# A change to a kernel

A Trainium2 kernel in raw Bass. Each change is traced through the code before it is run; then its result is given, and at the end why.

## The inputs

From the reference program:

~~~python
kernel_name = 'mk_vit_tower_d1_tok_img512_r4_b901d8'
~~~

The reference program's inputs, by name, type and shape:

~~~text
x: float32 [4, 3, 224, 224]
L0_tok_W: float32 [128, 48]
L0_tok_b: float32 [128]
L0_tok_cls: float32 [1, 1, 128]
L0_attn_Wq: float32 [128, 128]
L0_attn_bq: float32 [128]
L0_attn_Wk: float32 [128, 128]
L0_attn_bk: float32 [128]
L0_attn_Wv: float32 [128, 128]
L0_attn_bv: float32 [128]
L0_attn_Wa: float32 [1, 128]
L0_attn_ba: float32 [1]
L0_attn_Wb: float32 [1, 128]
L0_attn_bb: float32 [1]
L0_attn_cwq: float32 [128, 1, 4]
L0_attn_cbq: float32 [128]
L0_attn_cwk: float32 [128, 1, 4]
L0_attn_cbk: float32 [128]
L0_attn_cwv: float32 [128, 1, 4]
L0_attn_cbv: float32 [128]
L0_attn_norm_w: float32 [128]
L0_attn_Wg: float32 [128, 128]
L0_attn_bg: float32 [128]
L0_attn_Wo: float32 [128, 128]
L0_attn_bo: float32 [128]
L0_ffn_gfc1_w: float32 [128, 128]
L0_ffn_gfc1_b: float32 [128]
L0_ffn_gfc2_w: float32 [8, 128]
L0_ffn_gfc2_b: float32 [8]
L0_ffn_W1: float32 [512, 128]
L0_ffn_b1: float32 [512]
L0_ffn_W2: float32 [128, 512]
L0_ffn_b2: float32 [128]
L0_ffn_ln_g: float32 [128]
L0_ffn_ln_b: float32 [128]
L0_ffn_tv_W1: float32 [8, 512, 128]
L0_ffn_tv_b1: float32 [8, 512]
L0_ffn_tv_W2: float32 [8, 128, 512]
L0_ffn_tv_b2: float32 [8, 128]
L0_ffn_tv_ln_g: float32 [8, 128]
L0_ffn_tv_ln_b: float32 [8, 128]
~~~

## The kernel

This version passes the check below. Parts that the changes do not touch are left out, as marked.

~~~python
import concourse.bass as bass
from concourse import mybir
from contextlib import ExitStack
F32 = mybir.dt.float32
ALU = mybir.AluOpType
ACT = mybir.ActivationFunctionType
AX = mybir.AxisListType
NB = 4
IMG, PATCH = 224, 4
GRID = IMG // PATCH
TOK = GRID * GRID + 1
D = 128
C = 128
STEPS = -(-TOK // C)
# ... lines 15 to 20 stand in the diff
SUB = 32
SUBS = D // SUB
# ... lines 23 to 28 left out
GROUPS = STEPS // GROUP
UNITS = NB * GROUPS + 1
assert GROUP == NB and STEPS == GROUPS * GROUP + 1
def need(engine, semaphore, value):
    if not isinstance(value, int) or value > 0:
        engine.wait_ge(semaphore, value)
def apart(engine):
    engine.nop(nofuse=True)
def vit_tower(nc, x, tok_WT, tok_b, tok_cls, projections, biases, taps_kvq, norm_w, WoT, bo, gfc1_wT, gfc1_b, gfc2_wT, gfc2_b, W1, b1, W2, b2, ln_g, ln_b,
              tv_W1, tv_b1, tv_W2, tv_b2, tv_ln_g, tv_ln_b, out):
    ctx = ExitStack()
    with ctx:
        def sb(name, shape, dt=F32):
            return ctx.enter_context(nc.sbuf_tensor(name, shape, dt))
# ... lines 43 to 54 left out
        We = sb("We", [D, D])
        SA = sb("SA", [D, 516])
        SB = sb("SB", [D, 512])
# ... lines 58 to 61 left out
        h1buf = sb("h1buf", [D, NB, STEPS, C])
        hn_dram = nc.dram_tensor("hn_kept", (NB, D, STEPS, C), F32).ap()
# ... lines 64 to 70 stand in the diff
            offset[0] += n
            t = work[:, at:at + n]
            if len(shape) == 2:
                return t.rearrange("p (a c) -> p a c", a=shape[0])
            if len(shape) == 3:
                return t.rearrange("p (a b c) -> p a b c", a=shape[0], b=shape[1])
# ... lines 77 to 83 stand in the diff
        kvg = [tile(NB * 3 * D, NB, 3 * D) for _ in range(3)]
        kT = [tile(NB * D, NB, D) for _ in range(2)]
        qT = [tile(NB * D, NB, D) for _ in range(2)]
        decay_g = tile(NB * C + 2 * NB)
        decay = decay_g[:, 0:NB * C].rearrange("p (b c) -> p b c", b=NB)
        glast = decay_g[0:1, NB * C:NB * C + 2 * NB]
        cdecay = tile(NB * C, NB, C)
        Bm = [tile(NB * C, NB, C) for _ in range(2)]
        Pm = [tile(NB * C, NB, C) for _ in range(2)]
# ... lines 93 to 101 left out
        X = [tile(NB * C, NB, C) for _ in range(2)]
# ... lines 103 to 121 left out
        logit = sb("logit", [D, 8])
# ... lines 123 to 145 left out
        bank = [ctx.enter_context(nc.psum_tensor(f"bank{i}", [D, 512], F32)) for i in range(8)]
        blk_ps, X_ps = bank[0][:, 0:256], bank[0][:, 256:512]
        def by4(t):
            return t[:, :].rearrange("p (b c) -> p b c", b=NB)
# ... lines 150 to 157 left out
        Wc = pro[:, 1664:1664 + D]
        wmean = pro[:, 1792:1793]
        wsum = pro[:, 1794:1795]
# ... lines 161 to 167 left out
        selA = pro[0:TAPS, 4800:4800 + D]
        selB = pro[0:TAPS, 4930:4930 + D]
# ... lines 170 to 173 left out
        xt_in = [sem("xt_in0"), sem("xt_in1")]
# ... lines 175 to 179 left out
        zeroed = sem("zeroed")
        con = sem("con")
        taps_ps = sem("taps_ps")
        taps_kept = sem("taps_kept")
        Wc_ready = sem("Wc_ready")
        WcT_ps = sem("WcT_ps")
        WcT_ready = sem("WcT_ready")
# ... lines 187 to 190 left out
        pro_dve = sem("pro_dve")
# ... lines 192 to 195 left out
        h0_ps = sem("h0_ps")
# ... lines 197 to 199 left out
        var1e_ready = sem("var1e_ready")
        rstd1_ready = sem("rstd1_ready")
        r_out = sem("r_out")
        r_row_ps = sem("r_row_ps")
        r_row_ready = sem("r_row_ready")
        rrows_set = sem("rrows_set")
        rrows_in = sem("rrows_in")
        hist_ready = sem("hist_ready")
        xs_ready = sem("xs_ready")
        xs_shifted = sem("xs_shifted")
        kvg_ps = sem("kvg_ps")
        kvg_ready = sem("kvg_ready")
        logit_ready = sem("logit_ready")
        expo_ready = sem("expo_ready")
# ... lines 214 to 221 left out
        decay_ready = sem("decay_ready")
# ... lines 223 to 235 left out
        B_ready = sem("B_ready")
        P_ready = sem("P_ready")
        qrows_ps = sem("qrows_ps")
        ssq_ready = sem("ssq_ready")
# ... lines 240 to 269 left out
        og_ready = sem("og_ready")
        ogT_ps = sem("ogT_ps")
        ogT_ready = sem("ogT_ready")
# ... lines 273 to 282 left out
        relu_ready = sem("relu_ready")
# ... lines 284 to 287 left out
        def on(j, lag):
            return not isinstance(j, int) or 0 <= j + lag < STEPS
        first, last = -2, STEPS + 1
        WARM = 8
        def iterations(body):
            for j in range(first, last + 1):
                body(j, j % 2)
        LE, LF, LI, LC, LH = 2, 1, 0, -1, -2
        TV_FROM = 2
        block = ctx.enter_context(nc.Block())
        def row1(v):
            return v.rearrange("(a n) -> a n", a=1)
# ... lines 300 to 307 stand in the diff
        later_sp = [(nat[:, 0, :], WoT[:, :]), (nw_col, col1(norm_w))]
        later_act = [(nat[:, 1, :], gfc1_wT[:, :]), (gfc1_bc[:, :], col1(gfc1_b))]
        W_IN = 16 * (len(later_sp) + len(later_act))
        ffn = make_ffn(nc, ctx, sb, sem, work, locals())
        @block.sync
        def _(sp):
# ... lines 314 to 318 left out
            sp.dma_start(bo_rows[:, :], bo.partition_broadcast(D)).then_inc(bo_in, 16)
# ... lines 320 to 322 left out
            def body(j, par):
# ... lines 324 to 330 stand in the diff
                    s = j + LH
                    sp.wait_ge(hn_ready, s + 1)
                    sp.dma_start(hn_dram[:, :, bass.ds(s, 1), :].rearrange("b p s c -> p b (s c)"), hn).then_inc(hn_out, 16)
# ... lines 334 to 346 stand in the diff
                    sp.dma_start(hnT_dram[:, :, bass.ds(s, 1), :].rearrange("b p s c -> p b (s c)"), hnT).then_inc(hnT_out, 16)
                if on(j, LF):
                    s = j + LF
# ... lines 350 to 354 left out
                    sp.dma_start(g_raw[s % 2][:, 0:NB], g_dram[s, 0:NB * C].rearrange("(b t) -> t b", b=NB), allow_slow_non_contiguous=True).then_inc(g_in[s % 2], 16)
                    sp.dma_start(g_raw[s % 2][:, NB:3 * NB], g_dram[s, NB * C:NB * C + 2 * NB].partition_broadcast(D)).then_inc(g_in[s % 2], 16)
            iterations(body)
# ... lines 358 to 367 stand in the diff
            nc.scalar.activation(gate_sums[:, 0, :], ones[:, 0:NB], ACT.Silu)
            act.wait_ge(taps_ps, 1)
            for t, i in ((cwA, 0), (cwB, 4), (cbs, 2)):
                ins = nc.scalar.copy(t, bank[i][:, 0:384])
            ins.then_inc(taps_kept, 1)
            act.wait_ge(gate_ps, 1)
# ... lines 374 to 401 stand in the diff
                    act.wait_ge(gs_ready, s + 1)
                    need(act, o_ready, s)
# ... lines 404 to 413 stand in the diff
                    ins.then_inc(ssk_ready, 1)
                    act.wait_ge(q_ps, s + 1)
                    need(act, qm_ps, s - 1)
                    nc.scalar.activation(qT[p], by4(bank[4]), ACT.Silu).then_inc(qT_ready, 1)
                if on(j, LE):
                    s = j + LE
                    act.wait_ge(r_row_ps, s + 1)
# ... lines 421 to 427 stand in the diff
                    need(act, qn2_ready, s)
                    for b in range(NB):
                        ins = nc.scalar.activation(sq_q[:, b, :], by4(bank[1])[:, b, :], ACT.Square, accum_out=ssq[:, b:b + 1])
                    ins.then_inc(ssq_ready, 1)
                    act.wait_ge(kT_ps, s + 1)
                    nc.scalar.copy(kT[p], by4(bank[3])).then_inc(kT_ready, 1)
# ... lines 434 to 440 left out
                if on(j, LH):
# ... lines 442 to 445 left out
                    nc.scalar.copy(hnT, by4(bank[6])).then_inc(hnT_ready, 1)
                if on(j, LI):
                    s = j + LI
                    act.wait_ge(Y5ps_done, s + 1)
                    nc.scalar.copy(Y[32:64, :, 0:32], by32(bank[1])[32:64]).then_inc(Y5_ready, 1)
# ... lines 451 to 454 left out
                if on(j, LF):
                    s = j + LF
                    act.wait_ge(decay_ready, s + 1)
                    act.wait_ge(cneg_ready, s + 1)
                    need(act, P_ready, s)
# ... lines 460 to 463 left out
                if on(j, LE):
                    s = j + LE
# ... lines 466 to 472 stand in the diff
                    nc.scalar.copy(X[par][0:64, :, 64:128], by64(X_ps)[0:64]).then_inc(X6_ready, 1)
                if on(j, LC):
# ... lines 475 to 477 left out
                    nc.scalar.copy(ogT, by4(bank[7])).then_inc(ogT_ready, 1)
                if on(j, LH):
# ... lines 480 to 485 left out
                    ins.then_inc(relu_ready, 1)
# ... lines 487 to 489 left out
        def _(pool):
# ... lines 491 to 496 left out
            nc.gpsimd.affine_select(out=ident[:, :], in_=ones[:, :], pattern=[[-1, D]], compare_op=ALU.is_equal,
                                    fill=0.0, base=0, channel_multiplier=1).then_inc(con, 1)
            pool.wait_ge(con, 1)
            nc.gpsimd.affine_select(out=not_first[:, :], in_=ones[:, 0:NB], pattern=[[0, NB]], compare_op=ALU.is_gt,
                                    fill=0.0, base=0, channel_multiplier=1)
# ... lines 502 to 508 stand in the diff
                nc.gpsimd.affine_select(out=t[:, 64:128], in_=ones[0:TAPS, 0:64], pattern=[[0, 64]],
                                        compare_op=ALU.is_equal, fill=0.0, base=-high, channel_multiplier=1)
# ... lines 511 to 517 stand in the diff
                for i, k in enumerate(MASKED):
                    m = 1 << k
                    n = D // (2 * m)
                    v = masks[:, i, :].rearrange("p (n m) -> p n m", m=m)
                    nc.gpsimd.affine_select(out=v, in_=v, pattern=[[-2 * m, n], [0, m]], compare_op=ALU.is_ge,
                                            fill=0.0, base=-m, channel_multiplier=1).then_inc(con, 1)
                pool.wait_ge(con, 2 + len(MASKED))
                for i, k in enumerate(MASKED):
# ... lines 526 to 528 left out
                    nc.gpsimd.affine_select(out=v, in_=v, pattern=[[2 * m, n], [0, m]], compare_op=ALU.is_ge,
                                            fill=0.0, base=2 * m - 1, channel_multiplier=-1).then_inc(con, 1)
            def body(j, par):
                p = 1 - par
                if on(j, LE):
# ... lines 534 to 545 stand in the diff
                    need(pool, rstd2_ready, s)
                    apart(pool)
                    nc.gpsimd.tensor_scalar(var2e[:, :], mv2[:, :, 1], EPS, None, ALU.add).then_inc(var2e_ready, 1)
# ... lines 549 to 551 left out
                if on(j, LE):
# ... lines 553 to 556 left out
                    nc.gpsimd.tensor_scalar(var1e[:, :], mv1[:, :, 1], EPS, None, ALU.add).then_inc(var1e_ready, 1)
# ... lines 558 to 560 left out
                if on(j, LF):
                    s = j + LF
                    pool.wait_ge(logit_ready, s + 1)
                    need(pool, expo1_ready, s)
                    nc.gpsimd.tensor_tensor(expo[:, :], euler[:, :], logit[:, :], ALU.pow).then_inc(expo_ready, 1)
# ... lines 566 to 590 left out
        def _(dve):
            nc.vector.memset(We[:, :], 0.0).then_inc(We_zero, 1)
            ffn["vector_early"](dve)
            nc.vector.memset(Wc, 0.0)
            nc.vector.memset(WcT, 0.0)
            nc.vector.memset(SA[64:128, 256:386], 0.0)
            nc.vector.memset(xs[0], 0.0)
            nc.vector.memset(xs[1], 0.0)
            for t in X:
                nc.vector.memset(t, 0.0)
            nc.vector.memset(Y, 0.0)
            nc.vector.memset(state, 0.0).then_inc(zeroed, 1)
# ... lines 603 to 617 stand in the diff
                kv, q = bank[5][:, 0:256], bank[5][:, 256:384]
                nc.vector.tensor_tensor(SA[:, 0:256], cwA[:, 0:256], kv, ALU.mult).then_inc(pro_dve, 1)
                nc.vector.tensor_tensor(SA[:, 386:514], cwA[:, 256:384], q, ALU.mult).then_inc(pro_dve, 1)
                dve.wait_ge(pro_dve, 3)
                nc.vector.tensor_tensor(SA[:, 0:256], cbs[:, 0:256], SA[:, 0:256], ALU.add)
                nc.vector.tensor_tensor(SB[:, 0:256], cwB[:, 0:256], kv, ALU.mult)
                dve.wait_ge(pro_dve, 4)
                nc.vector.tensor_tensor(SA[:, 386:514], cbs[:, 256:384], SA[:, 386:514], ALU.add)
                nc.vector.tensor_tensor(SB[:, 384:512], cwB[:, 256:384], q, ALU.mult).then_inc(folded, 1)
            def output_weights():
                dve.wait_ge(con, 2)
                nc.vector.tensor_reduce(ident32[:, :], ident[:, :].rearrange("p (r c) -> p c r", r=SUBS), AX.X, ALU.add).then_inc(pro_dve, 1)
# ... lines 630 to 632 left out
                dve.wait_ge(pro_dve, 5)
                for t in Xd:
                    nc.vector.tensor_copy(t, ident32[:, :].unsqueeze(1).broadcast_to([D, NB, SUB]))
            def sub_masks():
                dve.wait_ge(con, 2 + 2 * len(MASKED))
                nc.vector.memset(masks32[:, :, :], 0.0).then_inc(masks32_zero, 1)
                dve.wait_ge(masks32_zero, 1)
                for i, k in enumerate(MASKED):
                    m = 1 << k
                    nc.vector.tensor_reduce(masks32[:, i, :].rearrange("p (n h m) -> p n h m", h=2, m=m)[:, :, 0, :],
                                            masks[:, i, :].rearrange("p (r n m) -> p n m r", r=SUBS, m=m), AX.X, ALU.add).then_inc(masks32_set, 1)
                dve.wait_ge(masks32_set, len(MASKED))
            def body(j, par):
                p = 1 - par
                def new_blocks(k):
# ... lines 648 to 658 left out
                    else:
                        nc.vector.tensor_tensor(newblk[k], by32(blk_ps), masks32[:, MASKED.index(k), :].unsqueeze(1).broadcast_to([D, NB, SUB]),
                                                ALU.mult).then_inc(blk_ready, 1)
                def grow(k):
# ... lines 663 to 666 left out
                    nc.vector.tensor_tensor(Xd[par], by32(X_ps), Xd[par], ALU.add).then_inc(X_ready, 1)
                    dve.wait_ge(X_ready, 5 * s + k + 1)
                    nc.vector.transpose(Yd[par].rearrange("p b c -> p (b c)"), Xd[par].rearrange("p b c -> p (b c)")).then_inc(Y_ready, 1)
                if on(j, LH):
# ... lines 671 to 674 left out
                    nc.vector.tensor_tensor(h, by4(bank[6]), h, ALU.add).then_inc(h1_ready, 1)
# ... lines 676 to 686 left out
                if on(j, LI):
# ... lines 688 to 690 left out
                    nc.vector.tensor_tensor(gs[par][:, :], g_raw[par][:, 0:NB], g_raw[par][:, 2 * NB:3 * NB], ALU.mult).then_inc(gs_ready, 1)
                grow(1)
                if on(j, LH):
# ... lines 694 to 703 left out
                    apart(dve)
                    for b in range(NB):
                        ins = nc.vector.bn_aggr(mv2[:, b, :], stats2[:, b, :])
                    ins.then_inc(mv2_ready, 1)
# ... lines 708 to 714 stand in the diff
                if j == first:
                    center_weights()
                if on(j, LE):
                    s = j + LE
                    def keep_h0():
# ... lines 720 to 722 left out
                        nc.vector.tensor_tensor(h, by4(bank[1]), bo_rows[:, :].unsqueeze(1).broadcast_to([D, NB, D]), ALU.add).then_inc(h0_kept, 1)
                    dve.wait_ge(h0_ps, s + 1)
# ... lines 725 to 753 left out
                if on(j, LF):
                    s = j + LF
                    dve.wait_ge(expo_ready, s + 1)
                    need(dve, ab_ready, s)
                    nc.vector.tensor_scalar(expo1[:, :], expo[:, :], 1.0, None, ALU.add).then_inc(expo1_ready, 1)
# ... lines 759 to 763 left out
                    nc.vector.tensor_tensor(ab0[:, :], ab[:, 0:NB], not_first[:, :], ALU.mult).then_inc(ab0_ready, 1)
# ... lines 765 to 772 left out
                if on(j, LI):
# ... lines 774 to 776 left out
                    nc.vector.tensor_scalar(vmean[:, :], vsum[:, :], 1.0 / D, None, ALU.mult).then_inc(vmean_ready, 1)
# ... lines 778 to 780 left out
                    for b in range(NB):
                        ins = nc.vector.tensor_scalar(vt[par][:, b, :], kvg[s % 3][:, b, D:2 * D], vmean[:, b:b + 1], knorm[:, b:b + 1],
                                                      ALU.subtract, ALU.mult)
                    ins.then_inc(vt_ready, 1)
                grow(4)
                if on(j, LC):
# ... lines 787 to 789 left out
                    need(dve, og_ready, NB * s)
                    need(dve, so2_ready, s)
# ... lines 792 to 798 stand in the diff
                    need(dve, knorm_ready, s)
# ... lines 800 to 804 left out
                    nc.vector.scalar_tensor_tensor(cneg[:, :], rk2[:, :], -1.0, ab[:, 4:8], ALU.mult, ALU.mult).then_inc(cneg_ready, 1)
                new_blocks(5)
                if on(j, LF):
# ... lines 808 to 811 left out
                    nc.vector.tensor_tensor_scan(decay.rearrange("p b c -> p (b c)"), bank[2][:, :],
                                                 ident4[:, :, :].rearrange("p b c -> p (b c)"), 0.0, ALU.mult, ALU.add).then_inc(decay_ready, 1)
                    dve.wait_ge(decay_ready, s + 1)
                    nc.vector.tensor_copy(glast[:, NB:2 * NB], ab[0:1, 0:NB])
                    nc.vector.tensor_tensor(glast[:, 0:NB], decay[0:1, :, C - 1], ab[0:1, 0:NB], ALU.mult).then_inc(glast_ready, 1)
                if on(j, LC):
# ... lines 818 to 820 left out
                    nc.vector.scalar_tensor_tensor(ovar[:, :], so2[:, :], 1.0 / D, qn2e[p][:, :], ALU.mult, ALU.add).then_inc(ovar_ready, 1)
                if j == first:
                    sub_masks()
                if on(j, LE):
                    s = j + LE
                    dve.wait_ge(rrows_in, 32 * (s + 1))
# ... lines 827 to 833 stand in the diff
                    dve.wait_ge(dm_ps, s + 1)
                    for b in range(NB):
                        ins = nc.vector.scalar_tensor_tensor(state[:, b, :], state[:, b, :], g_raw[p][:, NB + b:NB + b + 1], by4(bank[5])[:, b, :],
                                                             ALU.mult, ALU.add)
                    ins.then_inc(state_ready, 1)
                new_blocks(6)
# ... lines 840 to 846 stand in the diff
                                                             ALU.mult, ALU.mult).then_inc(og_ready, 1)
                if on(j, LF):
                    s = j + LF
# ... lines 850 to 852 left out
                    nc.vector.tensor_tensor(Bm[p], by4(bank[4]), cdecay, ALU.mult).then_inc(B_ready, 1)
                    dve.wait_ge(B_ready, s + 1)
# ... lines 855 to 860 left out
                    nc.vector.tensor_tensor(Xd[p][:, :, 1:SUB:2], Xd[p][:, :, 1:SUB:2], pairs, ALU.add).then_inc(X_ready, 1)
                    dve.wait_ge(X_ready, 5 * s + 1)
                    nc.vector.transpose(Yd[p].rearrange("p b c -> p (b c)"), Xd[p].rearrange("p b c -> p (b c)")).then_inc(Y_ready, 1)
                if on(j, LF):
# ... lines 865 to 867 left out
                    nc.vector.tensor_tensor(Pm[p], by4(bank[3]), cdecay, ALU.mult).then_inc(P_ready, 1)
                    dve.wait_ge(ssq_ready, s + 1)
                    need(dve, ovar_ready, s - 1)
                    nc.vector.tensor_scalar(qn2e[p][:, :], ssq[:, :], 1e-24, EPS, ALU.max, ALU.mult).then_inc(qn2_ready, 1)
# ... lines 872 to 874 left out
        def _(pe):
# ... lines 876 to 880 left out
            pe.wait_ge(con, 2)
# ... lines 882 to 886 left out
            def fold_weights():
                pe.wait_ge(zeroed, 1)
                pe.wait_ge(Wc_ready, 1)
                tr(bank[3][:, 0:D], Wc, ident[:, :]).then_inc(WcT_ps, 1)
                pe.wait_ge(WcT_ready, 1)
                pe.wait_ge(proj_in, 16 * len(projection))
                for to, at, n in ((0, 0, 256), (256, 384, 128)):
                    mm(bank[5][:, to:to + n], WcT, rhs_all[:, at:at + n], start=True, stop=False)
                    ins = mm(bank[5][:, to:to + n], onehot2, bias_row[:, at:at + n], start=False, stop=True)
                ins.then_inc(fold_ps, 1)
                for to, at, n in ((0, 256, 128), (128, 512, 2)):
                    mm(bank[6][:, to:to + n], WcT, rhs_all[:, at:at + n], start=True, stop=False)
                    ins = mm(bank[6][:, to:to + n], onehot2, bias_row[:, at:at + n], start=False, stop=True)
                ins.then_inc(gate_ps, 1)
            def body(j, par):
                p = 1 - par
                F_, I_, C_, H_, E_ = on(j, LF), on(j, LI), on(j, LC), on(j, LH), on(j, LE)
                s1, s0, c, h, e = j + LF, j + LI, j + LC, j + LH, j + LE
                def level_blocks(k):
                    if not I_:
                        return
                    if k <= 5:
                        pe.wait_ge(Y_ready, 5 * s0 + k)
                    else:
                        pe.wait_ge(Yd_kept, s0 + 1)
                        pe.wait_ge(Y5_ready, s0 + 1)
                        if E_:
                            pe.wait_ge(r_row_ready, e + 1)
                        if C_:
                            need(pe, ogT_ready, c)
                    need(pe, blk_ready, 6 * s0 + k - 1)
                    if k == 1:
                        need(pe, X6_ready, s0)
                    apart(pe)
                    for b in range(NB):
                        if k < 5:
                            for r in range(SUBS):
                                ins = mm(by32(blk_ps)[sub(r), b], Bm[par][sub(r), b, sub(r)], Yd[par][sub(r), b, :], start=True, stop=True)
                        elif k == 5:
                            for r in (0, 64):
                                ins = mm(by32(blk_ps)[r + 32:r + 64, b], Bm[par][r:r + 32, b, r + 32:r + 64],
                                         Yd[par][r:r + 32, b, :], start=True, stop=True)
                        else:
                            ins = mm(by64(bank[7])[64:128, b], Bm[par][0:64, b, 64:128], Y[0:64, b, :], start=True, stop=True)
                    ins.then_inc(blk_ps_done, 1)
                def level_update(k):
                    if not I_:
                        return
                    pe.wait_ge(blk_ready, 6 * s0 + k)
                    if k == 6:
                        pe.wait_ge(X5_ready, s0 + 1)
                        pe.wait_ge(Xd_kept, s0 + 1)
                    apart(pe)
                    if k == 5:
                        if F_:
                            pe.wait_ge(ssq_ready, s1 + 1)
                            apart(pe)
                        for b in range(NB):
                            ins = mm(by32(bank[1])[32:64, b], Xd[par][32:64, b, :], N5[32:64, b, :], start=True, stop=True)
                        ins.then_inc(Y5ps_done, 1)
                    for b in range(NB):
                        if k < 5:
                            for r in range(SUBS):
                                ins = mm(by32(X_ps)[sub(r), b], newblk[k][sub(r), b, :], Xd[par][sub(r), b, :], start=True, stop=True)
                        elif k == 5:
                            for r in (0, 64):
                                ins = mm(by32(X_ps)[r:r + 32, b], N5[r + 32:r + 64, b, :],
                                         Xd[par][r + 32:r + 64, b, :], start=True, stop=True)
# ... lines 955 to 964 stand in the diff
                        ins = mm(by4(bank[5])[:, b, :], kT[p][:, b, :], state[:, b, :], start=True, stop=True)
                    ins.then_inc(km_ps, 1)
                if H_:
                    pe.wait_ge(ogT_ready, h + 1)
                    need(pe, hnT_ready, h)
                    need(pe, o_ready, h + 1)
                    for b in range(NB):
# ... lines 972 to 1019 stand in the diff
                    pe.wait_ge(rstd1_ready, e + 1)
                    need(pe, ogT_ready, c)
                    tr(bank[7][0:NB, 0:C], rstd1[:, :], ident[:, :]).then_inc(r_row_ps, 1)
                level_blocks(4)
                if C_:
# ... lines 1025 to 1030 left out
                if F_:
                    pe.wait_ge(qT_ready, s1 + 1)
                    if E_:
                        pe.wait_ge(h0_kept, e + 1)
                    for b in range(NB):
                        ins = tr(by4(bank[1])[:, b, :], qT[p][:, b, :], ident[:, :])
                    ins.then_inc(qrows_ps, 1)
                if C_:
                    for b in range(NB):
# ... lines 1040 to 1046 stand in the diff
                level_blocks(5)
                if F_:
                    pe.wait_ge(ab0_ready, s1 + 1)
                    need(pe, decay_ready, s1)
                    for b in range(NB):
                        ins = tr(by4(bank[2])[:, b, :], ab0[:, b:b + 1].broadcast_to([D, D]), ident[:, :])
# ... lines 1053 to 1061 left out
                if F_:
                    pe.wait_ge(kT_ready, s1 + 1)
                    pe.wait_ge(qT_ready, s1 + 1)
# ... lines 1065 to 1078 left out
                if C_:
# ... lines 1080 to 1082 left out
                    for b in range(NB):
                        pe.wait_ge(og_ready, NB * c + b + 1)
# ... lines 1085 to 1092 left out
def make_ffn(nc, ctx, sb, sem, work, A):
    bank, h1buf, ones = A["bank"], A["h1buf"], A["ones"]
    by4 = A["by4"]
# ... lines 1096 to 1099 left out
    at = [0]
    HALF = GROUP // 2
    def tile(*shape):
        n = 1
        for k in shape:
            n *= k
        t = work[:, at[0]:at[0] + n]
        at[0] += n
        if len(shape) == 2:
            t = t.rearrange("p (a c) -> p a c", a=shape[0])
        if len(shape) == 3:
            t = t.rearrange("p (a b c) -> p a b c", a=shape[0], b=shape[1])
        return t
# ... lines 1113 to 1187 left out
    def row1(v):
        return v.rearrange("(a n) -> a n", a=1)
# ... lines 1190 to 1221 left out
    def sync(sp):
        def fetch(u):
            par = u % 2
            need(sp, hid_ps, FB * (u - 1))
            sp.dma_start(ghT[par][:, :, :], kept(hnT_dram, u)).then_inc(ghT_in[par], 16)
# ... lines 1227 to 1233 stand in the diff
        def store(u):
            par = u % 2
            if u < LASTU:
                sp.wait_ge(y_ready, u + 1)
                b, g = u // GROUPS, u % GROUPS
                dst = out[b, g * (GROUP * C):(g + 1) * (GROUP * C), :].rearrange("(t p) d -> p t d", p=C)
# ... lines 1240 to 1267 left out
    def vector(dve):
        def mix(b, k):
# ... lines 1270 to 1273 left out
            nc.vector.scalar_tensor_tensor(t.rearrange("p a c -> p (a c)"), tv[:, e, :, :].rearrange("p a c -> p (a c)"),
                                           g_all[:, b, e:e + 1], (nat[:, :, :] if e == 0 else t).rearrange("p a c -> p (a c)"),
                                           ALU.mult, ALU.add).then_inc(mix_step, 1)
        def mix0(k):
# ... lines 1278 to 1281 left out
            nc.vector.scalar_tensor_tensor(t[:, f:f + HALF, :].rearrange("p a c -> p (a c)"),
                                           tv[:, e, f:f + HALF, :].rearrange("p a c -> p (a c)"), g_all[:, 0, e:e + 1],
                                           (nat if e == 0 else t)[:, f:f + HALF, :].rearrange("p a c -> p (a c)"),
                                           ALU.mult, ALU.add).then_inc(mix0_step, 1)
        def finish(u):
# ... lines 1287 to 1290 left out
            nc.vector.tensor_tensor(y[par][:, :, :], nrm[par][:, :, :], tiles_of(h1buf, u), ALU.add).then_inc(y_ready, 1)
        dve.wait_ge(A["relu_ready"], STEPS)
        nc.vector.tensor_reduce(gh[:, :], A["gate_sums"][:, :, :].rearrange("p s b -> p b s"), AX.X, ALU.add).then_inc(gh_ready, 1)
# ... lines 1294 to 1332 left out
        par = LASTU % 2
# ... lines 1334 to 1434 left out
        par = LASTU % 2
# ... lines 1436 to 1443 left out
        mm = nc.tensor.matmul
# ... lines 1445 to 1551 left out
~~~

## The check

Each version is built for the chip and then run in the instruction-level simulator with its race detector on. The run must end, and the outputs must be finite and agree with the reference within bounds. A version can fail by a data race, a semaphore race, a deadlock, NaN or inf, wrong values, a read of memory that it has not written, or a refusal by the build. The simulator fills memory that was never written with NaN and refuses most reads of bytes that still belong to an earlier tile.

## Change 1, to the kernel above

~~~diff
--- before.py
+++ after.py
@@ -15,6 +15,9 @@
 LAST = TOK - C * (STEPS - 1)
 PIX = 3 * PATCH * PATCH
 KX = PIX + 3
+HALF_ROWS = 64
+UP = slice(HALF_ROWS, HALF_ROWS + KX)
+KV_PARTS = 3
 TAPS = 4
 HIST = TAPS - 1
 MASKED = (1, 2, 3, 4)
@@ -64,7 +67,7 @@
         hnT_dram = nc.dram_tensor("hnT_kept", (NB, D, STEPS, C), F32).ap()
         r_dram = nc.dram_tensor("r_kept", (STEPS, NB, C), F32).ap()
         g_dram = nc.dram_tensor("g_kept", (STEPS, NB * C + 2 * NB), F32).ap()
-        work = sb("work", [D, 25736])
+        work = sb("work", [D, 25744])
         offset = [0]
         def tile(n, *shape):
             at = offset[0]
@@ -77,7 +80,8 @@
             return t
         xt = [tile(NB * C, NB, C) for _ in range(2)]
         XW = HIST + C
-        xs = [tile(NB * XW, NB, XW) for _ in range(2)]
+        XS = XW + 1
+        xs = [tile(NB * XS, NB, XS) for _ in range(2)]
         streams_end = offset[0]
         rrows = tile(NB * C, NB, C)
         prologue_start = offset[0]
@@ -300,8 +304,8 @@
         def col1(v):
             return v.rearrange("(p a) -> p a", a=1)
         embedding = [
-            (We[0:PIX, :], tok_WT[:, :]), (We[PIX:PIX + 1, :], row1(tok_b)),
-            (We[PIX + 2:PIX + 3, :], tok_cls.rearrange("a b p -> (a b) p")),
+            (We[64:64 + PIX, :], tok_WT[:, :]), (We[64 + PIX:64 + PIX + 1, :], row1(tok_b)),
+            (We[64 + PIX + 2:64 + KX, :], tok_cls.rearrange("a b p -> (a b) p")),
         ]
         conv_taps = [(cwT, taps_kvq[:, :]), (cb_row[:, 0:384], row1(biases[514:898]))]
         projection = [(rhs_all[:, 0:514], projections[:, :]), (bias_row[:, 0:514], row1(biases[0:514]))]
@@ -324,7 +328,7 @@
                 s = j + LE + 1
                 if 2 <= s < STEPS:
                     sp.wait_ge(xs_ready, s - 1)
-                    sp.dma_start(xt[s % 2][0:KX], x[:, :, s * C:(s + 1) * C]).then_inc(xt_in[s % 2], 16)
+                    sp.dma_start(xt[s % 2][UP], x[:, :, s * C:(s + 1) * C]).then_inc(xt_in[s % 2], 16)
                 if 0 <= j - TV_FROM < NE:
                     ffn["load_tv"](sp, j - TV_FROM)
                 if on(j, LH):
@@ -334,13 +338,13 @@
                 if on(j, LE):
                     s = j + LE
                     sp.wait_ge(r_row_ready, s + 1)
-                    sp.dma_start(r_dram[s], rrows[64:64 + NB, 0, :]).then_inc(r_out, 16)
+                    sp.dma_start(r_dram[s], rrows[0:NB, 0, :]).then_inc(r_out, 16)
                     sp.wait_ge(r_out, 16 * (s + 1))
                     if s == 0:
                         sp.wait_ge(rrows_set, 1)
                     need(sp, xs_ready, s)
-                    sp.dma_start(rrows[0:PIX + 1], r_dram[s].partition_broadcast(PIX + 1)).then_inc(rrows_in, 16)
-                    sp.dma_start(rrows[PIX + 2:KX], r_dram[s:s + 1]).then_inc(rrows_in, 16)
+                    sp.dma_start(rrows[64:64 + PIX + 1], r_dram[s].partition_broadcast(PIX + 1)).then_inc(rrows_in, 16)
+                    sp.dma_start(rrows[64 + PIX + 2:64 + KX], r_dram[s:s + 1]).then_inc(rrows_in, 16)
                 if on(j, LH):
                     s = j + LH
                     sp.wait_ge(hnT_ready, s + 1)
@@ -358,10 +362,10 @@
             ffn["sync"](sp)
         @block.scalar
         def _(act):
-            act.dma_start(xt[0][0:KX], x[:, :, 0:C]).then_inc(xt_in[0], 16)
+            act.dma_start(xt[0][UP], x[:, :, 0:C]).then_inc(xt_in[0], 16)
             for dst, src in projection:
                 act.dma_start(dst, src).then_inc(proj_in, 16)
-            act.dma_start(xt[1][0:KX], x[:, :, C:2 * C]).then_inc(xt_in[1], 16)
+            act.dma_start(xt[1][UP], x[:, :, C:2 * C]).then_inc(xt_in[1], 16)
             for dst, src in later_act:
                 act.dma_start(dst, src).then_inc(w_in, 16)
             act.wait_ge(ones_set, 1)
@@ -374,28 +378,35 @@
             nc.scalar.copy(SA[0:64, 256:386], bank[6][0:64, 0:130]).then_inc(gate_kept, 1)
             def body(j, par):
                 p = 1 - par
-                def kvg_out(b):
+                def gates_out():
                     if on(j, LF):
                         s = j + LF
-                        act.wait_ge(kvg_ps, NB * s + b + 1)
-                        if b == 0:
-                            need(act, og_ready, NB * (s - 2))
+                        act.wait_ge(kvg_ps, KV_PARTS * s + 1)
+                        need(act, og_ready, NB * (s - 2))
+                        need(act, expo_ready, s)
+                        in_bank2 = bank[2][:, 0:3 * 130].rearrange("p (b c) -> p b c", b=3)
+                        nc.scalar.mul(logit[:, :].rearrange("p (a b) -> p b a", a=2)[:, 0:3, :], in_bank2[:, :, 128:130], -1.0)
+                        nc.scalar.mul(logit[:, 3:8:4], bank[7][:, 256:258], -1.0).then_inc(logit_ready, 1)
+                        nc.scalar.activation(kvg[s % 3][:, 0:3, 256:384], in_bank2[:, :, 0:128], ACT.Silu)
+                        nc.scalar.activation(kvg[s % 3][:, 3, 256:384], bank[7][:, 128:256], ACT.Silu).then_inc(kvg_ready, 1)
+                def kv_out(i):
+                    if on(j, LF):
+                        s = j + LF
+                        act.wait_ge(kvg_ps, KV_PARTS * s + i + 2)
+                        if i == 0:
                             need(act, kd_ready, s - 2)
                             need(act, vt_ready, s - 2)
-                            need(act, expo_ready, s)
-                        ins = nc.scalar.mul(logit[:, b:b + 5:4], bank[4 - b % 2][:, 384:386], -1.0)
-                        if b == NB - 1:
-                            ins.then_inc(logit_ready, 1)
-                        nc.scalar.activation(kvg[s % 3][:, b, :], bank[4 - b % 2][:, 0:384], ACT.Silu).then_inc(kvg_ready, 1)
-                kvg_out(0)
-                kvg_out(1)
+                        nc.scalar.activation(kvg[s % 3][:, 2 * i:2 * i + 2, 0:256], bank[4 - i][:, :].rearrange("p (b c) -> p b c", b=2),
+                                             ACT.Silu).then_inc(kvg_ready, 1)
+                gates_out()
+                kv_out(0)
+                kv_out(1)
                 if on(j, LC):
                     s = j + LC
                     act.wait_ge(z_ps, s + 1)
                     need(act, dm_ps, s)
                     nc.scalar.copy(Zn, by4(bank[5])).then_inc(Zn_ready, 1)
                     nc.scalar.copy(Xd[p], ident32[:, :].unsqueeze(1).broadcast_to([D, NB, SUB])).then_inc(X_reset, 1)
-                kvg_out(2)
                 if on(j, LC):
                     s = j + LC
                     act.wait_ge(qm_ps, s + 1)
@@ -404,10 +415,9 @@
                     for b in range(NB):
                         ins = nc.scalar.activation(QMs[:, b, :], by4(bank[6])[:, b, :], ACT.Copy, scale=gs[p][:, b:b + 1])
                     ins.then_inc(QMs_ready, 1)
-                kvg_out(3)
                 if on(j, LF):
                     s = j + LF
-                    act.wait_ge(kvg_ready, NB * (s + 1))
+                    act.wait_ge(kvg_ready, KV_PARTS * (s + 1))
                     need(act, kn2_ready, s)
                     for b in range(NB):
                         ins = nc.scalar.activation(sq[:, b, :], kvg[s % 3][:, b, 0:D], ACT.Square, accum_out=ssk[:, b:b + 1])
@@ -421,7 +431,7 @@
                     need(act, r_out, 16 * s)
                     if s == 0:
                         act.wait_ge(rrows_set, 1)
-                    nc.scalar.copy(rrows[64:64 + NB, 0, :], bank[7][0:NB, 0:C]).then_inc(r_row_ready, 1)
+                    nc.scalar.copy(rrows[0:NB, 0, :], bank[7][0:NB, 0:C]).then_inc(r_row_ready, 1)
                 if on(j, LF):
                     s = j + LF
                     act.wait_ge(qrows_ps, s + 1)
@@ -466,7 +476,7 @@
                     act.wait_ge(hist_ready, s + 1)
                     act.wait_ge(xs_ready, s + 1)
                     need(act, q_ps, s - 1)
-                    nc.scalar.copy(xs[par][64:64 + KX, :, 1:XW], xs[par][0:KX, :, 0:XW - 1]).then_inc(xs_shifted, 1)
+                    nc.scalar.copy(xs[par][0:KX, :, 1:XS], xs[par][UP, :, 0:XW]).then_inc(xs_shifted, 1)
                 if on(j, LI):
                     s = j + LI
                     act.wait_ge(Xps_done, 6 * s + 6)
@@ -502,7 +512,7 @@
             for b in range(NB):
                 nc.gpsimd.tensor_copy(ident4[:, b, :], ident[:, :])
             nc.gpsimd.memset(rrows, 1.0).then_inc(rrows_set, 1)
-            sel = ((selA, 3, 2), (selB, 1, 0))
+            sel = ((selA, 2, 3), (selB, 0, 1))
             for t, low, high in sel:
                 nc.gpsimd.affine_select(out=t[:, 0:64], in_=ones[0:TAPS, 0:64], pattern=[[0, 64]],
                                         compare_op=ALU.is_equal, fill=0.0, base=-low, channel_multiplier=1)
@@ -511,7 +521,7 @@
             nc.gpsimd.affine_select(out=onehot2.rearrange("p (h c) -> p h c", h=2), in_=ones[0:1, :].rearrange("p (h c) -> p h c", h=2),
                                     pattern=[[0, 2], [1, 64]], compare_op=ALU.is_equal, fill=0.0, base=-(PIX + 1), channel_multiplier=0)
             nc.gpsimd.affine_select(out=onehot1, in_=ones[0:1, :], pattern=[[1, D]],
-                                    compare_op=ALU.is_equal, fill=0.0, base=-(PIX + 1), channel_multiplier=0).then_inc(con, 1)
+                                    compare_op=ALU.is_equal, fill=0.0, base=-(64 + PIX + 1), channel_multiplier=0).then_inc(con, 1)
             pool.wait_ge(con, 2)
             pool.wait_ge(zeroed, 1)
             def level_masks():
@@ -534,12 +544,12 @@
                     s = j + LE
                     if s > 0:
                         pool.wait_ge(xs_ready, s)
+                        pool.wait_ge(xs_shifted, s)
                         need(pool, q_ps, s - 1)
-                        need(pool, xs_shifted, s - 1)
                         apart(pool)
-                        nc.gpsimd.tensor_copy(xs[par][0:KX, :, 0:HIST], xs[p][0:KX, :, C:XW]).then_inc(hist_ready, 1)
+                        nc.gpsimd.tensor_copy(xs[par][:, :, 0:HIST], xs[p][:, :, C:XW]).then_inc(hist_ready, 1)
                     else:
-                        nc.gpsimd.memset(xs[par][0:KX, :, 0:HIST], 0.0).then_inc(hist_ready, 1)
+                        nc.gpsimd.memset(xs[par][:, :, 0:HIST], 0.0).then_inc(hist_ready, 1)
                 if on(j, LH):
                     s = j + LH
                     pool.wait_ge(mv2_ready, s + 1)
@@ -603,15 +613,15 @@
             def center_weights():
                 dve.wait_ge(we_in, 16 * len(embedding))
                 dve.wait_ge(zeroed, 1)
-                nc.vector.tensor_reduce(wsum[0:KX, :], We[0:KX, :], AX.X, ALU.add).then_inc(pro_dve, 1)
+                nc.vector.tensor_reduce(wsum[UP, :], We[UP, :], AX.X, ALU.add).then_inc(pro_dve, 1)
                 dve.wait_ge(pro_dve, 1)
-                nc.vector.tensor_scalar(wmean[0:KX, :], wsum[0:KX, :], 1.0 / D, None, ALU.mult).then_inc(pro_dve, 1)
+                nc.vector.tensor_scalar(wmean[UP, :], wsum[UP, :], 1.0 / D, None, ALU.mult).then_inc(pro_dve, 1)
                 dve.wait_ge(pro_dve, 2)
-                nc.vector.tensor_scalar(Wc[0:KX, :], We[0:KX, :], wmean[0:KX, :], None, ALU.subtract).then_inc(Wc_ready, 1)
+                nc.vector.tensor_scalar(Wc[UP, :], We[UP, :], wmean[UP, :], None, ALU.subtract).then_inc(Wc_ready, 1)
             def fold_weights():
                 dve.wait_ge(WcT_ps, 1)
                 nc.vector.tensor_copy(WcT.rearrange("p (h c) -> p h c", h=2)[:, :, 0:KX],
-                                      bank[3][:, 0:KX].unsqueeze(1).broadcast_to([D, 2, KX])).then_inc(WcT_ready, 1)
+                                      bank[3][:, UP].unsqueeze(1).broadcast_to([D, 2, KX])).then_inc(WcT_ready, 1)
             def fold_taps():
                 dve.wait_ge(fold_ps, 1)
                 dve.wait_ge(taps_kept, 1)
@@ -708,7 +718,7 @@
                 new_blocks(2)
                 if on(j, LI):
                     s = j + LI
-                    dve.wait_ge(kvg_ready, NB * (s + 1))
+                    dve.wait_ge(kvg_ready, KV_PARTS * (s + 1))
                     need(dve, vmean_ready, s)
                     nc.vector.tensor_reduce(vsum[:, :], kvg[s % 3][:, :, D:2 * D], AX.X, ALU.add).then_inc(vsum_ready, 1)
                 grow(2)
@@ -792,7 +802,7 @@
                     nc.vector.tensor_tensor(o, by4(bank[6]), QMs, ALU.add).then_inc(o_ready, 1)
                 if on(j, LF):
                     s = j + LF
-                    dve.wait_ge(kvg_ready, NB * (s + 1))
+                    dve.wait_ge(kvg_ready, KV_PARTS * (s + 1))
                     dve.wait_ge(ssk_ready, s + 1)
                     dve.wait_ge(ab_ready, s + 1)
                     need(dve, rk2_ready, s)
@@ -827,7 +837,7 @@
                     dve.wait_ge(xt_in[par], 16 * (s // 2 + 1))
                     need(dve, q_ps, s - 1)
                     need(dve, hist_ready, s)
-                    nc.vector.tensor_tensor(xs[par][0:KX, :, HIST:XW], rrows[0:KX], xt[par][0:KX, :, :],
+                    nc.vector.tensor_tensor(xs[par][UP, :, HIST:XW], rrows[UP], xt[par][UP, :, :],
                                             ALU.mult).then_inc(xs_ready, 1)
                 if on(j, LC):
                     s = j + LC
@@ -840,7 +850,7 @@
                 if on(j, LC):
                     s = j + LC
                     dve.wait_ge(oscale_ready, s + 1)
-                    dve.wait_ge(kvg_ready, NB * (s + 1))
+                    dve.wait_ge(kvg_ready, KV_PARTS * (s + 1))
                     need(dve, ogT_ps, s)
                     for b in range(NB):
                         nc.vector.scalar_tensor_tensor(og[:, b, :], o[:, b, :], oscale[:, b:b + 1], kvg[s % 3][:, b, 2 * D:3 * D],
@@ -955,10 +965,42 @@
                         else:
                             ins = mm(by64(X_ps)[0:64, b], N6[64:128, b, :], X[par][64:128, b, 64:128], start=True, stop=True)
                     ins.then_inc(Xps_done, 1)
-                def kvg_rows(b):
-                    t = bank[4 - b % 2]
-                    mm(t[:, 0:386], xs[p][:, b, HIST:XW], SA[:, 0:386], start=True, stop=False)
-                    mm(t[:, 0:256], xs[p][:, b, 1:1 + C], SB[:, 0:256], start=False, stop=True).then_inc(kvg_ps, 1)
+                def kv_rows(b):
+                    if not F_:
+                        return
+                    if b == 0:
+                        pe.wait_ge(xs_ready, s1 + 1)
+                        pe.wait_ge(xs_shifted, s1 + 1)
+                        need(pe, B_ready, s1)
+                    if b == 2:
+                        need(pe, P_ready, s1)
+                    t = bank[4 - b // 2][:, 256 * (b % 2):256 * (b % 2) + 256]
+                    mm(t, xs[p][:, b, HIST:XW], SA[:, 0:256], start=True, stop=False)
+                    ins = mm(t, xs[p][:, b, 1:1 + C], SB[:, 0:256], start=False, stop=True)
+                    if b % 2 == 1:
+                        ins.then_inc(kvg_ps, 1)
+                def gates_and_h0():
+                    if F_:
+                        pe.wait_ge(xs_shifted, s1 + 1)
+                        need(pe, decay_ready, s1)
+                        if C_:
+                            need(pe, ogT_ready, c)
+                    if E_:
+                        pe.wait_ge(xt_in[par], 16 * (e // 2 + 1))
+                        need(pe, relu_ready, h)
+                        if C_:
+                            need(pe, ssq_ready, c + 1)
+                    apart(pe)
+                    for b in range(NB):
+                        if F_:
+                            t = bank[2][:, 130 * b:130 * b + 130] if b < 3 else bank[7][:, 128:258]
+                            gate = mm(t, xs[p][0:KX, b, HIST + 1:XS], SA[0:KX, 256:386], start=True, stop=True)
+                            if b == NB - 1:
+                                gate.then_inc(kvg_ps, 1)
+                        if E_:
+                            ins = mm(by4(bank[1])[:, b, :], xt[par][UP, b, :], We[UP, :], start=True, stop=True)
+                            if b == NB - 1:
+                                ins.then_inc(h0_ps, 1)
                 if C_:
                     need(pe, state_ready, c)
                     for b in range(NB):
@@ -972,48 +1014,31 @@
                         ins = mm(by4(bank[6])[:, b, :], ogT[:, b, :], Wo_T[:, :], start=True, stop=True)
                     ins.then_inc(wo_ps, 1)
                 level_blocks(1)
-                if F_:
-                    pe.wait_ge(xs_ready, s1 + 1)
-                    pe.wait_ge(xs_shifted, s1 + 1)
-                    need(pe, B_ready, s1)
-                    kvg_rows(0)
+                gates_and_h0()
+                if j == first:
+                    fold_weights()
                 level_update(1)
-                if F_:
-                    need(pe, P_ready, s1)
-                    kvg_rows(1)
+                kv_rows(0)
+                kv_rows(1)
+                level_blocks(2)
+                kv_rows(2)
+                level_update(2)
+                kv_rows(3)
                 if C_:
                     pe.wait_ge(Rn_ready, c + 1)
                     pe.wait_ge(X6_ready, c + 1)
                     for b in range(NB):
                         ins = mm(by4(bank[5])[:, b, :], X[p][:, b, :], Rn[:, b, :], start=True, stop=True)
                     ins.then_inc(z_ps, 1)
-                level_blocks(2)
-                if E_:
-                    pe.wait_ge(xt_in[par], 16 * (e // 2 + 1))
-                    need(pe, relu_ready, h)
-                    if C_:
-                        need(pe, ssq_ready, c + 1)
-                    for b in range(NB):
-                        ins = mm(by4(bank[1])[:, b, :], xt[par][0:KX, b, :], We[0:KX, :], start=True, stop=True)
-                    ins.then_inc(h0_ps, 1)
-                if j == first:
-                    fold_weights()
-                level_update(2)
-                if F_:
-                    pe.wait_ge(kvg_ready, NB * s1 + 1)
-                    kvg_rows(2)
+                level_blocks(3)
                 if C_:
                     need(pe, h1_ready, c)
                     for b in range(NB):
                         ins = mm(by4(bank[6])[:, b, :], qT[p][:, b, :], state[:, b, :], start=True, stop=True)
                     ins.then_inc(qm_ps, 1)
-                level_blocks(3)
-                if F_:
-                    pe.wait_ge(kvg_ready, NB * s1 + 2)
-                    kvg_rows(3)
                 level_update(3)
                 if F_:
-                    pe.wait_ge(kvg_ready, NB * s1 + 3)
+                    pe.wait_ge(kvg_ready, KV_PARTS * s1 + 2)
                     mm(bank[4][:, :], SA[:, 386:514], xs[p][:, :, HIST:XW], start=True, stop=False)
                     mm(bank[4][:, :], SB[:, 384:512], xs[p][:, :, 1:1 + C], start=False, stop=True).then_inc(q_ps, 1)
                 if E_:
@@ -1040,7 +1065,7 @@
                         ins = mm(by4(bank[5])[:, b, :], kd[p][:, b, :], Zn[:, b, :], start=True, stop=True)
                     ins.then_inc(dm_ps, 1)
                 if F_:
-                    pe.wait_ge(kvg_ready, NB * s1 + 4)
+                    pe.wait_ge(kvg_ready, KV_PARTS * s1 + 3)
                     for b in range(NB):
                         ins = tr(by4(bank[3])[:, b, :], kvg[s1 % 3][:, b, 0:D], ident[:, :])
                     ins.then_inc(kT_ps, 1)
@@ -1227,7 +1252,7 @@
             need(sp, fhnb_ready, u - 1)
             sp.dma_start(fhn[par][:, :, :], kept(hn_dram, u)).then_inc(fhn_in[par], 16)
         sp.wait_ge(A["q_ps"], STEPS)
-        sp.wait_ge(A["kvg_ps"], NB * STEPS)
+        sp.wait_ge(A["kvg_ps"], KV_PARTS * STEPS)
         sp.wait_ge(A["hist_ready"], STEPS)
         sp.wait_ge(A["hn_out"], 16 * STEPS)
         sp.wait_ge(A["hnT_out"], 16 * STEPS)
~~~

### Trace

1. Diff in order.
- Constants: HALF_ROWS 64, UP = 64:115 (KX = 51), KV_PARTS 3.
- `work` 25736 → 25744; `xs` rows go from 131 to XS = 132 columns.
- We, xt, rrows, wsum, wmean, Wc and the live half of xs move to partitions 64:115. The r row moves to rrows[0:4]. `WcT` reads bank[3][:, UP].
- ACT: `gates_out` reads bank 2 and bank 7. `kv_out` reads banks 4 and 3. kvg_ready goes from 4 to 3 per step, and the shift copy now runs upper → lower.
- Pool: selA/selB taps swapped, onehot1 at 113, history copy on all partitions with a wait on xs_shifted ≥ s.
- DVE: kvg_ready counts; xs product on UP.
- PE: `kv_rows`, `gates_and_h0`; z_ps and qm_ps later; new kvg_ready values.
- FFN sync: kvg_ps count.

2. Sizes. xt is 2·512 and xs was 2·524, now 2·528: +8 words, matching 25744 − 25736. That is 32 bytes per partition. FFN tiles over `work` are in left-out lines, and the stream area only grows there.

3. Does the swap of halves keep the convolution? XW = 131. DVE puts token t at upper column 3+t. ACT writes lower[1:132] = upper[0:131], so lower column c holds upper c−1. `xs[:, b, 3:131]` gives upper t, lower t−1. `1:1+C` gives upper t−2, lower t−3. SA needs tap 2 low and 3 high, SB 0 low and 1 high. The new `sel` has (2,3) and (0,1). The conv bias goes to row 64+49 = 113, the constant row of the upper half, once. Arithmetic agrees.

4. The gate product: `xs[p][0:KX, b, HIST+1:XS]`, columns 4:132 of the lower half, equals upper 3:131, the current token. Weights are SA[0:51, 256:386], written by ACT from bank[6][0:64, 0:130]. WcT carries two copies from columns 64:115 of the transpose, and Wc is nonzero only in those rows, so rows 0:51 of bank 6 are right. onehot2 sets row 49 in each half, so the bias is included. The SA copy precedes every xs_shifted increment on ACT, which is a strict FIFO.

5. Who wrote each xs byte? DVE zeroes both tiles whole, under the new width. At s=0 Pool sets [:, :, 0:3]; for s=1 it reads xs[0][:, :, 128:131], upper from DVE (xs_ready ≥ 1) and lower from ACT (xs_shifted ≥ 1). The dropped `xs_shifted, s − 1` is weaker than the new wait. At s=2 the overwrite of xs[0] needs q_ps ≥ 1; PE matmuls complete in order and q comes after gates and kv of that step. ACT's overwrite of the lower half waits hist_ready ≥ s+1, which includes Pool's read of that buffer.

6. rrows: ACT writes rows 0:4, the DMA takes them out, then fills 64:113 and 114. Row 113 stays 1.0 from the memset. The DVE product has all operands starting at partition 64, so there is no quadrant mismatch between its SBUF inputs. rrows[0:4] is guarded by r_out ≥ 16·s.

7. Counts. PE per step s: gates → 3s+1, b=1 → 3s+2, b=3 → 3s+3. ACT waits 3s+1, 3s+2, 3s+3. kvg_ready climbs the same way: for s=0 the values are 1, 2, 3; for s=24 they are 73, 74, 75. The sp wait is 75 = 3·25. q into bank 4 waits 3s+2, after `kv_out(0)` read bank 4. kT into bank 3 waits 3s+3. All printed waits on these semaphores use KV_PARTS.

8. PSUM groups. Bank 4 takes b=0 in 0:256, start then accumulate, and only then b=1 in 256:512. The second start clears bits over the whole bank, as the Trainium skill's PSUM page says, but b=0 is already complete and its data stays. Bank 3 likewise, with only bank 0 work between kv_rows(2) and (3). Gate slices are single matmuls: 0:130, 130:260, 260:390, and bank 7 128:258.

9. Bank 2 before gates: DVE's scan of step s−1 is covered by decay_ready ≥ s1. After: ab0_ready implies only the logit reads; is the Silu read open when PE transposes ab0 into bank 2? q already waited kvg_ready ≥ 3·s1+2 in PE order, past both Silu reads. Closed.

10. Bank 7 before gates. At j=−1, s1=0, could ACT still read the r row of j=−2? Gates wait xs_shifted ≥ 1, and that shift follows the r copy on ACT. At j=1 onward ogT of the previous step is covered by ogT_ready ≥ c. Level 6 results were consumed before `level_update(6)`. After gates, the r transpose follows q and its kvg_ready wait. No overlap remains.

11. Bank 1: h0 is now earlier. At j=0, C_ is false, so ssq_ready is not waited; could Square of step 0 still read bank 1? PE waited kT_ready ≥ 1 at j=−1, and ACT increments that after the Squares. At j=−1, xs_shifted ≥ 1 also stands before h0, resting on DVE's xs_ready after the h0 block. Y5's read is covered by Y5_ready in level 6.

12. Row tiles: gates use array rows 0:64 and h0 rows 64:128, interleaved. Two row tiles of one tiling mode must not write the same quadrant of one bank at once. Their banks are 2/7 and 1, so they never meet.

13. Shapes. logit viewed (b a) gives a·4+b for b 0..2, and 3:8:4 gives 3 and 7, as before. The bank 2 view is [D,3,130], kvg out [D,3,128]. kv views are [D,2,256] on both sides. All PSUM accesses here are fp32 reads by ACT.

14. Cycles. PE: kv 0..3, z, level_blocks(3), qm, level_update(3), q. ACT: gates, kv0, kv1, Zn, QMs: the same order. level_update(2) needs DVE's new_blocks(2), which stands before h0_ps. kv needs B_ready and P_ready of s−1, and gates need ogT, decay and xs_shifted from the prior iteration. At j=−2 only h0 and then the fold run, as DVE expects: center, h0, fold. At j=23 E_ is false and only gates run.

15. Weighing. The riskiest new access is the gate write to bank 7 beside the r row and ogT reads. It is closed by `pe.wait_ge(xs_shifted, s1 + 1)` and `need(pe, ogT_ready, c)` before it, and by the kvg_ready wait at q after it. Left-out users of banks 2 and 7 and of `work` are the residual doubt. No printed line leads to a fault, so the forecast is a pass.

Verdict before the run: it passes the check (chance of passing: 85 in 100).

### Result

The version passed the check. It also gave the right result on a Trainium2 chip.

## Why change 1 passed

A near version failed with a data race:

~~~text
RaceCondition: Serialization hazard (Pool instruction with Q7 core 0 writing SBUF partitions 64-79 then Pool instruction with Q7 core 4 writing SBUF partitions 64-79): the earlier instruction is Pool instruction #24 and engine Pool is only synchronized with Pool instructions through #23 when the current instruction issues; two Q7 cores both reading, or both writing, the same 16 SBUF partitions at the same time can corrupt data and hang the Pool engine (seen on trn2 hardware). Make the Pool engine wait for the earlier instruction's completion before it issues the current one.
Earlier instruction:
[cut]
~~~

From that version to this one:

~~~diff
--- before.py
+++ after.py
@@ -545,10 +545,10 @@
                     if s > 0:
                         pool.wait_ge(xs_ready, s)
+                        pool.wait_ge(xs_shifted, s)
                         need(pool, q_ps, s - 1)
-                        need(pool, xs_shifted, s - 1)
                         apart(pool)
-                        nc.gpsimd.tensor_copy(xs[par][UP, :, 0:HIST], xs[p][UP, :, C:XW]).then_inc(hist_ready, 1)
+                        nc.gpsimd.tensor_copy(xs[par][:, :, 0:HIST], xs[p][:, :, C:XW]).then_inc(hist_ready, 1)
                     else:
-                        nc.gpsimd.memset(xs[par][UP, :, 0:HIST], 0.0).then_inc(hist_ready, 1)
+                        nc.gpsimd.memset(xs[par][:, :, 0:HIST], 0.0).then_inc(hist_ready, 1)
                 if on(j, LH):
                     s = j + LH
~~~

The easiest break was the history write on Pool. With the live half moved to partitions 64:115, the near version wrote `xs[par][UP, :, 0:HIST]`, an operand starting at 64. Counted from that start, Q7 core 0 serves 64-79. A Pool instruction starting at 0 gives those partitions to core 4. The message names exactly this: instruction #24 with core 0 on 64-79, then core 4 on 64-79, with Pool synchronized only through #23. Likely #24 is the s = 0 `memset`; the second party, cut off, is likely the next full-height Pool write, such as `var1e`.

The deciding rule comes from the message. The GPSIMD page supports its second half: consecutive Pool instructions are no barrier between cores.

This version writes `xs[par][:, :, 0:HIST]`, start 0, so core 4 owns 64-79 in both instructions. The full-height copy now also reads the lower half that ACT shifts, and `pool.wait_ge(xs_shifted, s)` covers that read. The lower columns it writes are overwritten by ACT only after `act.wait_ge(hist_ready, s + 1)`. PE's earlier reads are covered by `need(pool, q_ps, s - 1)`.

The trace in hindsight. The forecast was right. Step 5 carried most of it: it ordered the full-height history copy against ACT, DVE and PE, and its waits hold when recounted. The omission is in steps 5 and 15: neither asked which Q7 core serves partitions 64-79, or how the history write stands against neighbouring Pool instructions, and step 15 ranked bank 7 as the riskiest access. Recounted: `work` grows by 8 words, STEPS is 25, kvg_ps ends at 75, and the onehot1 row is 113. Step 2 left `work` in the FFN open, step 11 leaned on the h0 block whose end is left out, and step 15 left hidden users of banks 2 and 7 open. The check and the correct chip result settle these doubts for this version.

To carry over. When a change moves a Pool operand to another start partition, recount which Q7 core serves each group of 16 partitions and compare with neighbouring Pool instructions that have no completion wait between them. If the operand is widened to start at 0 instead, check the waits for the extra partitions it reads and writes.
